# A change to a kernel

A Trainium2 kernel in Tile for eight cores. Each change is traced through the code before it is run; then its result is given, and at the end why.

## The inputs

From the reference program:

~~~python
kernel_name = 'mk_seq_postln_d1_jaxref_r4_d491ce'
~~~

The reference program's inputs, by name, type and shape, before any split over the cores:

~~~text
L0_attn_x: bfloat16 [2, 2048, 256]
L0_attn_Wq_w: bfloat16 [256, 256]
L0_attn_Wq_b: bfloat16 [256]
L0_attn_Wk_w: bfloat16 [256, 256]
L0_attn_Wk_b: bfloat16 [256]
L0_attn_Wv_w: bfloat16 [256, 256]
L0_attn_Wv_b: bfloat16 [256]
L0_attn_convq_w: bfloat16 [256, 256, 3]
L0_attn_convq_b: bfloat16 [256]
L0_attn_convk_w: bfloat16 [256, 256, 3]
L0_attn_convk_b: bfloat16 [256]
L0_attn_qproj_w: bfloat16 [256, 512]
L0_attn_qproj_b: bfloat16 [256]
L0_attn_kproj_w: bfloat16 [256, 512]
L0_attn_kproj_b: bfloat16 [256]
L0_attn_tau1_w: bfloat16 [512, 1, 3]
L0_attn_tau1_b: bfloat16 [512]
L0_attn_tau2_w: bfloat16 [16, 512, 1]
L0_attn_tau2_b: bfloat16 [16]
L0_attn_del1_w: bfloat16 [512, 1, 3]
L0_attn_del1_b: bfloat16 [512]
L0_attn_del2_w: bfloat16 [16, 512, 1]
L0_attn_del2_b: bfloat16 [16]
L0_attn_out_w: bfloat16 [256, 256]
L0_attn_out_b: bfloat16 [256]
L0_ffn_weight: bfloat16 [256, 256]
L0_ffn_bias: bfloat16 [256]
L0_ffn_delta_w: bfloat16 [256, 8]
L0_ffn_delta_act: bfloat16 [1]
~~~

## The kernel

This version passes the check below. Parts that the changes do not touch are left out, as marked.

~~~python
from concourse import mybir
import concourse.bass as bass
f32 = mybir.dt.float32
bf16 = mybir.dt.bfloat16
i32 = mybir.dt.int32
ACT = mybir.ActivationFunctionType
ALU = mybir.AluOpType
AX = mybir.AxisListType
L, D = 2048, 256
GROUPS = [list(range(8))]
UQ = 256
NU = 16
# ... lines 13 to 23 left out
def kernel(tc, ins, outs):
    nc = tc.nc
    I = {k.replace("L0_attn_", "").replace("L0_ffn_", "f_"): v for k, v in ins.items()}
    out = outs[0]
    x = I["x"]
    pid = nc.partition_id()
    a_ = nc.snap(pid // 4)
    g_ = nc.snap(pid % 4)
    dr = nc.dram_tensor("gates", [8, 32, 512], bf16)
    with tc.tile_pool(name="sb", bufs=1) as sb, tc.tile_pool(
        name="wk", bufs=2
    ) as wk, tc.tile_pool(name="ps", bufs=1, space=bass.MemoryType.PSUM) as ps:
        def psA(shape, dt=f32):
            return ps.tile(shape, dt, name="psA", tag="A", bufs=2)
        def psB(shape, dt=f32):
# ... lines 39 to 54 stand in the diff
        nc.scalar.dma_start(out=P_sb[64:128, :], in_=I["kproj_w"][:, :])
        nc.scalar.dma_start(out=P_sb[0:64, :], in_=I["qproj_w"][:, :])
        for n, e in (("k", nc.sync), ("q", nc.scalar)):
            C_sb[n] = sb.tile([128, 2, 768], bf16, name="C_" + n)
            e.dma_start(
                out=C_sb[n][:], in_=I["conv%s_w" % n].rearrange("(oc p) i j -> p oc (i j)", p=128)
            )
        for n in ("k", "q"):
            W_sb[n] = sb.tile([128, 2, 256], bf16, name="W_" + n)
            nc.sync.dma_start(
                out=W_sb[n][:], in_=I["W%s_w" % n].rearrange("(ic p) c -> p ic c", p=128)
            )
        ident = sb.tile([128, 128], bf16, name="ident")
        zero = sb.tile([128, 512], bf16, name="zero")
        nc.vector.memset(zero[:], 0.0)
        nc.vector.memset(ident[:], 1.0)
        nc.gpsimd.affine_select(
            out=ident[:], in_=ident[:], compare_op=ALU.is_equal, fill=0.0, base=0,
            pattern=[[-1, 128]], channel_multiplier=1,
        )
        b1 = sb.tile([128, 8], bf16, name="b1")
        for k, n in enumerate(("tau1_b", "del1_b")):
            nc.gpsimd.dma_start(
                out=b1[:, 4 * k : 4 * k + 4].rearrange("p (cc par) -> p cc par", cc=2),
                in_=I[n].rearrange("(cc p par) -> p cc par", cc=2, p=128),
            )
        Wt2 = sb.tile([32, 512], bf16, name="Wt2")
        nc.gpsimd.dma_start(out=Wt2[0:16, :], in_=I["tau2_w"].rearrange("h c one -> h (c one)"))
        nc.gpsimd.dma_start(out=Wt2[16:32, :], in_=I["del2_w"].rearrange("h c one -> h (c one)"))
        b2 = sb.tile([32, 1], bf16, name="b2")
        nc.gpsimd.dma_start(out=b2[0:16, :], in_=I["tau2_b"].rearrange("(h one) -> h one", one=1))
        nc.gpsimd.dma_start(out=b2[16:32, :], in_=I["del2_b"].rearrange("(h one) -> h one", one=1))
        bqk = {}
        for n, e in (("k", nc.gpsimd), ("q", nc.sync)):
            t = sb.tile([128, 2, 2], bf16, name="bb_" + n)
            e.dma_start(out=t[:, 0, :], in_=I["W%s_b" % n].rearrange("(ic p) -> p ic", p=128))
            e.dma_start(out=t[:, 1, :], in_=I["conv%s_b" % n].rearrange("(ic p) -> p ic", p=128))
            pb = sb.tile([128, 1], bf16, name="pb_" + n)
            for half in range(2):
                e.dma_start(
                    out=pb[64 * half : 64 * half + 64, :],
                    in_=I["%sproj_b" % n].rearrange("(h one) -> h one", one=1),
                )
            bqk[n] = (t, pb)
        Wv_sb = sb.tile([64, 256], bf16, name="Wv_sb")
        nc.sync.dma_start(out=Wv_sb[:], in_=I["Wv_w"][:, :])
        ow_sb = sb.tile([128, 2, 256], bf16, name="ow_sb")
        fw_sb = sb.tile([128, 2, 256], bf16, name="fw_sb")
        dw_sb = sb.tile([128, 2, 8], bf16, name="dw_sb")
# ... lines 104 to 110 stand in the diff
            nc.sync.dma_start(out=fw_sb[:], in_=I["f_weight"].rearrange("(oc p) c -> p oc c", p=128))
            nc.sync.dma_start(out=dw_sb[:], in_=I["f_delta_w"].rearrange("(oc p) c -> p oc c", p=128))
            nc.sync.dma_start(
                out=da_sb[:], in_=I["f_delta_act"].rearrange("(a b) -> a b", a=1).to_broadcast([128, 1])
            )
            nc.sync.dma_start(
                out=ob_sb[:], in_=I["out_b"].rearrange("(a b) -> a b", a=1).to_broadcast([128, 256])
            )
# ... lines 119 to 125 stand in the diff
                    "one p qb c -> (one p) qb c"
                ),
            )
# ... lines 129 to 136 stand in the diff
            QX = sb.tile([128, 2, 2048], bf16, name="QX")
            KX = sb.tile([128, 2, 2048], bf16, name="KX")
            scl = sb.tile([32, 1], f32, name="scl")
            nc.vector.memset(scl[:], 0.5)
            nc.vector.memset(scl[0:16, :], 0.125)
            W2T = sb.tile([128, 8, 32], bf16, name="W2T")
            nc.vector.memset(W2T[:], 0.0)
            cb = {n: sb.tile([128, 1], f32, name="cb_" + n) for n in "qk"}
            for n in "qk":
                nc.vector.memset(cb[n][:], 0.0)
            for b in (32, 96):
                nc.vector.memset(cb["q"][b : b + 16], 1.0)
                nc.vector.memset(cb["q"][b : b + 1], 0.0)
# ... lines 150 to 159 stand in the diff
                for n in range(4):
                    for cc in range(2):
                        nc.tensor.transpose(
                            pt[:, cc, 128 * n : 128 * n + 128],
                            x_sb[:, 4 * g4 + n, 128 * cc : 128 * cc + 128],
# ... lines 165 to 171 stand in the diff
            xo = sb.tile([128, 2, 514], bf16, name="xo")
            nc.vector.tensor_copy(xo[:], xT[:, :, bass.ds(g_ * 512 + 1, 514)])
            b1f = sb.tile([128, 8], f32, name="b1f")
            nc.vector.tensor_copy(b1f[:], b1[:])
            b2h = sb.tile([32, 1], f32, name="b2h")
# ... lines 177 to 194 stand in the diff
                nc.tensor.transpose(
                    pt[:, i, :], Wt2[:, cc * 256 + par : cc * 256 + 256 : 2], ident[0:32, 0:32]
                )
            nc.vector.tensor_copy(W2T[:, 0:4, 0:16], pt[:, :, 0:16])
            nc.vector.tensor_copy(W2T[:, 4:8, 16:32], pt[:, :, 16:32])
            PT = sb.tile([128, 4, 128], bf16, name="PT")
# ... lines 201 to 207 stand in the diff
                pb_ = psB([128, 2, 3, 64])
                for qk, n in enumerate(("q", "k")):
                    hs = slice(64 * qk, 64 * qk + 64)
                    for j in range(3):
                        for oc in range(2):
                            nc.tensor.matmul(
                                pb_[:, qk, j, :],
                                lhsT=C_sb[n][:, oc, ic * 384 + j : ic * 384 + 384 : 3],
                                rhs=PT[:, 2 + oc, hs],
                                start=(oc == 0), stop=(oc == 1 and j != 1),
                            )
                        if j == 1:
                            nc.tensor.matmul(
                                pb_[:, qk, j, :], lhsT=ident[:], rhs=PT[:, ic, hs], start=False, stop=True
                            )
                nc.vector.tensor_copy(Bh[:, ic], pb_[:])
                nc.vector.tensor_tensor(Bl[:, ic], pb_[:], Bh[:, ic], op=ALU.subtract)
            Ah = sb.tile([128, 2, 2, 3, 64], bf16, name="Ah")
            Al = sb.tile([128, 2, 2, 3, 64], bf16, name="Al")
            def foldA(cc):
                pa_ = psB([128, 2, 192])
                for qk, n in enumerate(("q", "k")):
                    k = 0
                    for ic in range(2):
                        for bt in (Bh, Bl):
                            nc.tensor.matmul(
                                pa_[:, qk, :], lhsT=W_sb[n][:, ic, 128 * cc : 128 * cc + 128],
                                rhs=bt[:, ic, qk].rearrange("p j h -> p (j h)"),
                                start=(k == 0), stop=(k == 3),
                            )
                            k += 1
                nc.vector.tensor_copy(Ah[:, cc].rearrange("p a j h -> p a (j h)"), pa_[:])
                nc.vector.tensor_tensor(
# ... lines 241 to 257 stand in the diff
            nc.vector.tensor_scalar(td[:], tg[:], scl[:], scl[:], op0=ALU.mult, op1=ALU.add)
            with tc.collective(replica_groups=GROUPS, shared_outs=[dr[:]], sems=1) as cc_:
                (recv,) = cc_.sems
                inc = cc_.remote_dma_broadcast_einops(dr[:], td[:], remote_sem=recv, repeat="R p f -> S R p f")
                cc_.wait_inc(recv, inc, acquire=[dr[:]])
            tb = sb.tile([128, 2, 512], bf16, name="tb")
# ... lines 264 to 274 stand in the diff
                    ident[:].rearrange("q (ap hh d) -> q ap hh d", hh=2, d=16),
                )
            btot, bed = {}, {}
            def biases(n):
# ... lines 279 to 298 stand in the diff
                nc.vector.tensor_copy(bc[:, 0:4], pbz[:])
                nc.vector.tensor_copy(bc[:, 4:5], pbias[:])
                tot = sb.tile([128, 1], f32, name="btot_" + n)
                nc.vector.tensor_reduce(tot[:], bc[:], axis=AX.X, op=ALU.add)
                btot[n], bed[n] = tot, bc
# ... lines 304 to 314 stand in the diff
                                t0 = 512 * (2 * pair + half) + j + 1
                                nc.tensor.matmul(
                                    pp[64 * half : 64 * half + 64, :], lhsT=at[:, cc, qk, j, :],
                                    rhs=xT[:, cc, t0 : t0 + 512], start=(k == 0), stop=(k == 11),
                                )
                            k += 1
                return pp
            def edge(n, pair, pp):
                if pair == 0:
                    nc.vector.tensor_tensor(pp[0:64, 0:1], pp[0:64, 0:1], bed[n][0:64, 0:1], op=ALU.subtract)
                else:
                    nc.vector.tensor_tensor(
                        pp[64:128, 511:512], pp[64:128, 511:512], bed[n][64:128, 2:3], op=ALU.subtract
                    )
            def kpieces(pair, pp):
                edge("k", pair, pp)
                nc.scalar.activation(hi["k"][:, pair], pp[:], ACT.Identity, bias=btot["k"][:])
# ... lines 332 to 351 stand in the diff
                e.tensor_tensor(qf[:, pair, cs], qp[:, pair, cs], tb[:, pair, cs], op=ALU.mult)
                nc.scalar.copy(hi["q"][:, pair, cs], qf[:, pair, cs])
                e.tensor_tensor(lo["q"][:, pair, cs], qf[:, pair, cs], hi["q"][:, pair, cs], op=ALU.subtract)
            def qrep(pair, ch):
                cs = slice(256 * ch, 256 * ch + 256)
                for p in range(2):
                    pq = psB([128, 2, 256])
                    for half in range(2):
                        for m, t in enumerate((hi, lo)):
                            nc.tensor.matmul(
                                pq[:, half], lhsT=sel[:, m, half, p, :], rhs=t["q"][:, pair, cs],
                                start=(m == 0), stop=(m == 1),
                            )
                    dst = QX[:, p, 1024 * pair : 1024 * pair + 1024].rearrange("q (a b) -> q a b", a=2)[:, :, cs]
                    nc.scalar.activation(dst, pq[:], ACT.Identity, bias=cb["q"][:])
# ... lines 367 to 388 stand in the diff
                nc.gpsimd.memset(t[:], 0.0)
            VX = sb.tile([128, 16, 4, 32], bf16, name="VX")
            nc.gpsimd.memset(VX[:], 1.0)
# ... lines 392 to 401 stand in the diff
                    nc.tensor.transpose(pt[:, cc, :], Wv_sb[:, 128 * cc : 128 * cc + 128], ident[0:64, 0:64])
                nc.scalar.copy(WvT[:], pt[:])
            def vproj(hf):
                pv = psB([128, 8, 64])
                for n in range(8):
                    for cc in range(2):
                        t0 = 2 + 128 * (8 * hf + n)
                        nc.tensor.matmul(
                            pv[:, n, :], lhsT=xT[:, cc, t0 : t0 + 128], rhs=WvT[:, cc, :],
                            start=(cc == 0), stop=(cc == 1),
                        )
                nc.scalar.copy(
                    VX[:, 8 * hf : 8 * hf + 8, :, 0:16], pv[:].rearrange("p n (h d) -> p n h d", h=4)
                )
            def q1():
                pq1 = project("q", 1)
# ... lines 418 to 447 stand in the diff
                for qb in range(4):
                    nc.gpsimd.tensor_tensor(xres[:, qb], xr[:, qb], obf[:], op=ALU.add)
            sca = sb.tile([128, 17], f32, name="sca")
            scb = sb.tile([128, 17], f32, name="scb")
            rscb = sb.tile([128, 17], f32, name="rscb")
            wmul = sb.tile([128, 16], f32, name="wmul")
            fwf = sb.tile([128, 512], f32, name="fwf")
            def scales():
                nc.scalar.activation(sca[:, 0:16].rearrange("p (a b) -> p a b", a=2), dw_sb[:], ACT.Tanh, scale=4.0)
                nc.scalar.activation(sca[:, 16:17], da_sb[:], ACT.Tanh, scale=4.0)
                nc.scalar.activation(scb[:], sca[:], ACT.Exp, scale=0.34657359027997264)
                nc.scalar.activation(rscb[:], sca[:], ACT.Exp, scale=-0.34657359027997264)
                nc.gpsimd.tensor_scalar(wmul[:], scb[:, 0:16], scb[:, 16:17], None, op0=ALU.mult)
                nc.gpsimd.tensor_copy(fwf[:], fw_sb[:].rearrange("p a b -> p (a b)"))
            def quantise(dst, src, nb, inv_extra, mul_extra, e, sfx):
                am = wk.tile([128, nb], f32, name="am" + sfx)
                s3 = src.rearrange("p (b k) -> p b k", k=32)
                nc.vector.tensor_reduce(am[:], s3, axis=AX.X, op=ALU.max, apply_absolute_value=True)
                e.tensor_scalar(am[:], am[:], 1e-30, None, op0=ALU.max)
                pw = wk.tile([128, nb], f32, name="pw" + sfx)
# ... lines 468 to 470 left out
                iv = wk.tile([128, nb], f32, name="iv" + sfx)
                nc.vector.reciprocal(iv[:], pw[:])
                if len(inv_extra.shape) == 2 and inv_extra.shape[1] == 1:
                    e.tensor_scalar(iv[:], iv[:], inv_extra, 4.0, op0=ALU.mult, op1=ALU.mult)
                else:
                    nc.vector.scalar_tensor_tensor(iv[:], iv[:], 4.0, inv_extra, op0=ALU.mult, op1=ALU.mult)
                if mul_extra is not None:
                    e.tensor_tensor(pw[:], pw[:], mul_extra, op=ALU.mult)
                e.tensor_scalar(pw[:], pw[:], 0.25, None, op0=ALU.mult)
                xs = wk.tile([128, nb * 32], f32, name="xs" + sfx)
                e.tensor_tensor(
                    xs[:].rearrange("p (b k) -> p b k", k=32), s3,
                    iv[:].unsqueeze(2).to_broadcast([128, nb, 32]), op=ALU.mult,
                )
                e.tensor_scalar(xs[:], xs[:], 6.0, -6.0, op0=ALU.min, op1=ALU.max)
                yield
                mg = wk.tile([128, nb * 32], f32, name="mg" + sfx)
# ... lines 488 to 490 left out
                e.tensor_scalar(mg[:], mg[:], 1.0, 6291456.0, op0=ALU.max, op1=ALU.mult)
                e.tensor_tensor(xs[:], xs[:], mg[:], op=ALU.add)
                e.tensor_tensor(xs[:], xs[:], mg[:], op=ALU.subtract)
                e.tensor_tensor(
                    dst.rearrange("p (b k) -> p b k", k=32), xs[:].rearrange("p (b k) -> p b k", k=32),
                    pw[:].unsqueeze(2).to_broadcast([128, nb, 32]), op=ALU.mult,
                )
            fwq = sb.tile([128, 2, 256], bf16, name="fwq")
            fwT = sb.tile([128, 2, 256], bf16, name="fwT")
            wq = quantise(
                fwq[:].rearrange("p a b -> p (a b)"), fwf[:], 16, rscb[:, 0:16], wmul[:], nc.gpsimd, "w"
            )
            def fwt(dc):
                pt = psB([128, 2, 128], bf16)
                for oc in range(2):
                    nc.tensor.transpose(pt[:, oc, :], fwq[:, oc, 128 * dc : 128 * dc + 128], ident[:])
                nc.scalar.copy(fwT[:, dc, :].rearrange("p (a b) -> p a b", a=2), pt[:])
            Osb = {}
# ... lines 509 to 515 stand in the diff
                q0 = UQ * qs + 128 * qt
                b = 64 * hh
                tl = psA([128, 1024])
                for c in range(2):
                    k0 = 1024 * kh + 512 * c
                    nc.tensor.matmul(
                        tl[:, 512 * c : 512 * c + 512], lhsT=QX[b : b + 64, p, q0 : q0 + 128],
                        rhs=KX[b : b + 64, p, k0 : k0 + 512], start=True, stop=True,
                    )
                nc.vector.tensor_reduce(mx[:, qt, hh, kh : kh + 1], tl[:], axis=AX.X, op=ALU.max)
                if s == 3 and hh == 1:
# ... lines 527 to 529 left out
            def mpath(u):
                qs, p = divmod(u, 2)
                q0 = UQ * qs
                mn = mneg[u % 2]
                pm = psB([128, 256])
                for qt in range(2):
                    nc.tensor.matmul(
                        pm[:, 128 * qt : 128 * qt + 128], lhsT=mn[:, qt, :], rhs=ident[:], start=True, stop=True
                    )
                for hh in range(2):
                    r = 64 * hh + 32
                    nc.scalar.copy(QX[r : r + 1, p, q0 : q0 + UQ], pm[r : r + 1, :])
            Pt = {}
            def SB(j, c):
                u, s = divmod(j, 4)
                qs, p = divmod(u, 2)
                q0 = UQ * qs
                for hh in (1, 0) if c == 0 else (0, 1):
                    tl = psB([128, 2, UQ])
                    for kk in range(2):
                        kt = 4 * s + 2 * c + kk
                        b = 64 * hh
                        nc.tensor.matmul(
                            tl[:, kk, :], lhsT=KX[b : b + 64, p, 128 * kt : 128 * kt + 128],
                            rhs=QX[b : b + 64, p, q0 : q0 + UQ], start=True, stop=True,
                        )
                    pt_ = wk.tile([128, 2, UQ], bf16, name="Pt", bufs=12)
                    nc.scalar.activation(pt_[:], tl[:], ACT.Exp)
                    Pt[j, c, hh] = pt_
            def PV(j, c):
# ... lines 560 to 567 stand in the diff
                        q4 = 2 * hh + kk
                        nc.tensor.matmul(
                            po[32 * q4 : 32 * q4 + 32, :], lhsT=VX[:, kt, 2 * p + hh, :],
                            rhs=Pt[j, c, hh][:, kk, :], start=(kt < 2), stop=(kt >= 14),
                            skip_group_check=True,
# ... lines 573 to 602 stand in the diff
                ag = wk.tile([128, 2], f32, name="ag" + sfx)
                nc.vector.bn_aggr(ag[:], st[:])
                rs = wk.tile([128, 1], f32, name="rs" + sfx)
                nc.gpsimd.tensor_scalar(rs[:], ag[:, 1:2], 1e-5, None, op0=ALU.add)
                nc.gpsimd.tensor_tensor(rs[:], rs[:], mhalf[:], op=ALU.pow)
# ... lines 608 to 626 stand in the diff
                y1 = wk.tile([128, 256], f32, name="y1")
                e.tensor_scalar(y1[:], y[:], ag[:, 0:1], rs[:], op0=ALU.subtract, op1=ALU.mult)
                yield 2
                xq = wk.tile([128, 256], bf16, name="xq")
                for _ in quantise(xq[:], y1[:], 8, rscb[:, 16:17], None, e, "a"):
                    yield 2
                yb = wk.tile([128, 256], f32, name="yb")
                nc.gpsimd.tensor_tensor(yb[:], y1[:], fb_sb[:], op=ALU.add)
                yield 3
                pt_ = psB([128, 2, 128], bf16)
                for dc in range(2):
                    nc.tensor.transpose(pt_[:, dc, :], xq[:, 128 * dc : 128 * dc + 128], ident[:])
                xqT = wk.tile([128, 2, 128], bf16, name="xqT")
                nc.scalar.copy(xqT[:], pt_[:])
                yield 1
                pz = psB([128, 256])
                for dc in range(2):
                    nc.tensor.matmul(pz[:], lhsT=xqT[:, dc, :], rhs=fwT[:, dc, :], start=(dc == 0), stop=(dc == 1))
                z = wk.tile([128, 256], f32, name="z")
                nc.vector.tensor_tensor(z[:], pz[:], yb[:], op=ALU.add)
                ag, rs = ln_stats(z[:], "b")
                zo = wk.tile([128, 256], bf16, name="zo")
                e.tensor_scalar(zo[:], z[:], ag[:, 0:1], rs[:], op0=ALU.subtract, op1=ALU.mult)
                ev = wk.tile([128, 8, 256], bf16, name="ev")
# ... lines 651 to 653 left out
                    c_.wait_inc(rv, inc, acquire=[ev[:]])
                for b in range(2):
                    (nc.sync, nc.scalar)[b if qb == 3 else 0].dma_start(
                        out=out[b, 512 * qb : 512 * qb + 512, :].rearrange("(g p) c -> p g c", p=128),
                        in_=ev[:, 4 * b : 4 * b + 4, :],
                    )
            todo = {}
            def at(step, f, *args):
                todo.setdefault(step, []).append((f, args))
            def chain(step, gen):
# ... lines 664 to 673 stand in the diff
            at(5, qsplit, 1, 0, nc.gpsimd)
            at(7, qrep, 1, 0)
            at(9, qsplit, 1, 1, nc.gpsimd)
            at(11, qrep, 1, 1)
            at(12, owt, 0)
            at(13, owt, 1)
            at(14, resid)
            at(15, scales)
            at(16, next, wq, None)
            at(18, next, wq, None)
            at(22, fwt, 0)
            at(23, fwt, 1)
            LAG = 5
            last = 64 + LAG + 1
            i = 0
            while i <= last or any(k >= i for k in todo):
                j = i - LAG
                if i < 64:
                    SA(i, 0)
                if 0 <= j < 64:
                    SB(j, 0)
                if 0 <= j - 1 < 64:
                    PV(j - 1, 0)
                if i < 64:
                    SA(i, 1)
                if i % 4 == 0 and 4 <= i <= 64:
                    mpath(i // 4 - 1)
                if 0 <= j < 64:
# ... lines 702 to 711 stand in the diff
~~~

## The check

Each version is built for the chip and then run in the instruction-level simulator with its race detector on. The run must end, and the outputs must be finite and agree with the reference within bounds. A version can fail by a data race, a semaphore race, a deadlock, NaN or inf, wrong values, a read of memory that it has not written, or a refusal by the build. The simulator fills memory that was never written with NaN and refuses most reads of bytes that still belong to an earlier tile. Tile gives a tile its slot at its first write; tiles of one tag take their slots in the order in which the code first writes them, while other ready work may be reordered; a deadlock over slots is found when the kernel is built. The race detector takes semaphore waits and drains, with what follows from them, as order. Queue order serves between TensorE's matmuls and transposes, except in the row-tile case below; on another engine it does not order a compute instruction's write after an earlier compute instruction's read, whatever the distance. It also counts as data races, when nothing orders them, two engines on one PSUM bank and 32-partition quadrant, reads included; two matmuls from different row tiles of one tiling mode into one bank and quadrant; and two Pool instructions in which different Q7 cores both read or both write the same 16 partitions, the cores being counted from each operand's start partition. A wait on an engine's compute instruction covers its earlier compute instructions. Most reads of SBUF or PSUM bytes last written under another tensor's name are refused, padding included.

## Change 1, to the kernel above

~~~diff
--- before.py
+++ after.py
@@ -39,16 +39,16 @@
             return ps.tile(shape, dt, name="psB", tag="B", bufs=3)
         def psO(shape, dt=f32):
             return ps.tile(shape, dt, name="psO", tag="O", bufs=1)
+        wd = sb.tile([128, 2, 2, 6], bf16, name="wd")
+        for k, n in enumerate(("tau1_w", "del1_w")):
+            (nc.sync, nc.scalar)[k].dma_start(
+                out=wd[:, k], in_=I[n].rearrange("(cc p par) one j -> p cc (par one j)", cc=2, p=128)
+            )
         x_sb = sb.tile([128, 16, 256], bf16, name="x_sb")
         for q, e in enumerate((nc.sync, nc.scalar, nc.sync, nc.scalar)):
             e.dma_start(
                 out=x_sb[:, 4 * q : 4 * q + 4, :],
                 in_=x[0, 512 * q : 512 * q + 512, :].rearrange("(n p) c -> p n c", p=128),
-            )
-        wd = sb.tile([128, 2, 2, 6], bf16, name="wd")
-        for k, n in enumerate(("tau1_w", "del1_w")):
-            (nc.gpsimd, nc.sync)[k].dma_start(
-                out=wd[:, k], in_=I[n].rearrange("(cc p par) one j -> p cc (par one j)", cc=2, p=128)
             )
         C_sb, W_sb = {}, {}
         P_sb = sb.tile([128, 512], bf16, name="P_sb")
@@ -104,7 +104,7 @@
         da_sb = sb.tile([128, 1], bf16, name="da_sb")
         ob_sb = sb.tile([128, 256], bf16, name="ob_sb")
         fb_sb = sb.tile([128, 256], bf16, name="fb_sb")
-        bv_sb = sb.tile([64, 4], bf16, name="bv_sb")
+        bv_sb = sb.tile([128, 2], bf16, name="bv_sb")
         xr = sb.tile([128, 4, 256], bf16, name="xr")
         def late_loads():
             nc.sync.dma_start(out=ow_sb[:], in_=I["out_w"].rearrange("(oc p) c -> p oc c", p=128))
@@ -119,7 +119,7 @@
             nc.sync.dma_start(
                 out=fb_sb[:], in_=I["f_bias"].rearrange("(a b) -> a b", a=1).to_broadcast([128, 256])
             )
-            nc.sync.dma_start(out=bv_sb[:], in_=I["Wv_b"].rearrange("(r p) -> p r", p=64))
+            nc.sync.dma_start(out=bv_sb[:], in_=I["Wv_b"].rearrange("(r p) -> p r", p=128))
             nc.sync.dma_start(
                 out=xr[:],
                 in_=x.rearrange("one (qb g p) c -> (one g) p qb c", g=4, p=128)[bass.ds(g_, 1)].rearrange(
@@ -129,8 +129,15 @@
         E = mybir.EngineType
         with tc.manual_schedule(engines={E.PE, E.Activation, E.DVE, E.Pool}):
             warm = psO([128, 512])
-            for _ in range(10):
-                nc.tensor.matmul(warm[:], lhsT=zero[:, 0:128], rhs=zero[:], start=True, stop=True)
+            def dummies(n, t):
+                for _ in range(n):
+                    nc.tensor.matmul(
+                        t[:, 256:512], lhsT=zero[:, 0:128], rhs=zero[:, 0:256],
+                        start=True, stop=True, skip_group_check=True,
+                    )
+            gdum = sb.tile([1, 1], bf16, name="gdum")
+            nc.scalar.activation(gdum[:], zero[0:1, 0:1], ACT.Gelu)
+            dummies(14, warm)
             xT = sb.tile([128, 2, 2052], bf16, name="xT")
             nc.vector.memset(xT[:, :, 0:2], 0.0)
             nc.vector.memset(xT[:, :, 2050:2052], 0.0)
@@ -150,10 +157,10 @@
                 nc.vector.memset(cb["k"][b : b + 1], 1.0)
             sel = sb.tile([128, 4, 2, 2, 128], bf16, name="sel")
             nc.gpsimd.memset(sel[:], 0.0)
-            dg = sb.tile([128, 24, 128], bf16, name="dg")
+            dg = sb.tile([128, 18, 128], bf16, name="dg")
             wdf = sb.tile([128, 24], f32, name="wdf")
             nc.vector.tensor_copy(wdf[:], wd[:].rearrange("p a b c -> p (a b c)"))
-            for i in range(24):
+            for i in range(18):
                 nc.vector.tensor_scalar(dg[:, i, :], ident[:], wdf[:, i : i + 1], None, op0=ALU.mult)
             for g4 in range(4):
                 pt = psB([128, 2, 512], bf16)
@@ -165,7 +172,8 @@
                             ident[:],
                         )
                 dst = xT[:, :, 2 + 512 * g4 : 2 + 512 * g4 + 512]
-                if g4 % 2:
+                dummies(2, warm)
+                if g4 != 1:
                     nc.scalar.copy(dst, pt[:])
                 else:
                     nc.vector.tensor_copy(dst, pt[:])
@@ -177,18 +185,29 @@
             nc.vector.tensor_scalar(b2h[:], b2[:], 0.5, None, op0=ALU.mult)
             gl = sb.tile([128, 8, 512], bf16, name="gl")
             pg = psO([32, 512])
-            def conv(i):
+            def conv_pe(i):
                 pd = psA([128, 512])
                 for j in range(3):
                     nc.tensor.matmul(
                         pd[:], lhsT=dg[:, 3 * i + j, :], rhs=xo[:, (i // 2) % 2, j : j + 512],
                         start=(j == 0), stop=(j == 2),
                     )
-                nc.scalar.activation(gl[:, i, :], pd[:], ACT.Gelu, bias=b1f[:, i : i + 1])
-            def w2(i):
-                nc.tensor.matmul(pg[:], lhsT=W2T[:, i, :], rhs=gl[:, i, :], start=(i == 0), stop=(i == 7))
-            conv(0)
-            conv(1)
+                return pd
+            def conv_ew(i, e):
+                acc = sb.tile([128, 512], f32, name="acc%d" % i)
+                cc = (i // 2) % 2
+                e.tensor_scalar(acc[:], xo[:, cc, 0:512], wdf[:, 3 * i : 3 * i + 1], None, op0=ALU.mult)
+                for j in (1, 2):
+                    e.scalar_tensor_tensor(
+                        acc[:], xo[:, cc, j : j + 512], wdf[:, 3 * i + j : 3 * i + j + 1], acc[:],
+                        op0=ALU.mult, op1=ALU.add,
+                    )
+                return acc
+            def gelu(i, t):
+                nc.scalar.activation(gl[:, i, :], t[:], ACT.Gelu, bias=b1f[:, i : i + 1])
+            def w2(i, first, last):
+                nc.tensor.matmul(pg[:], lhsT=W2T[:, i, :], rhs=gl[:, i, :], start=first, stop=last)
+            c6 = conv_ew(6, nc.vector)
             pt = psB([128, 4, 32], bf16)
             for i in range(4):
                 cc, par = i // 2, i % 2
@@ -201,7 +220,20 @@
             pt = psB([128, 4, 128], bf16)
             for k in range(4):
                 nc.tensor.transpose(pt[:, k, :], P_sb[:, 128 * k : 128 * k + 128], ident[:])
+            c7 = conv_ew(7, nc.vector)
             nc.vector.tensor_copy(PT[:], pt[:])
+            gelu(0, conv_pe(0))
+            gelu(1, conv_pe(1))
+            gelu(2, conv_pe(2))
+            w2(0, True, False)
+            gelu(3, conv_pe(3))
+            gelu(6, c6)
+            w2(1, False, False)
+            gelu(4, conv_pe(4))
+            w2(2, False, False)
+            gelu(5, conv_pe(5))
+            w2(3, False, False)
+            gelu(7, c7)
             Bh = sb.tile([128, 2, 2, 3, 64], bf16, name="Bh")
             Bl = sb.tile([128, 2, 2, 3, 64], bf16, name="Bl")
             def foldB(ic):
@@ -241,17 +273,12 @@
                     Al[:, cc].rearrange("p a j h -> p a (j h)"), pa_[:],
                     Ah[:, cc].rearrange("p a j h -> p a (j h)"), op=ALU.subtract,
                 )
-            for i in range(2, 8):
-                conv(i)
-                w2(i - 2)
-                if i == 3:
-                    foldB(0)
-                if i == 4:
-                    foldB(1)
-                if i == 6:
-                    foldA(0)
-            w2(6)
-            w2(7)
+            foldB(0)
+            for i in (6, 4, 5, 7):
+                w2(i, False, i == 7)
+            foldB(1)
+            foldA(0)
+            foldA(1)
             tg = sb.tile([32, 512], f32, name="tg")
             nc.scalar.activation(tg[:], pg[:], ACT.Tanh, bias=b2h[:], scale=0.5)
             td = sb.tile([32, 512], bf16, name="td")
@@ -264,11 +291,10 @@
             for pair in range(2):
                 for half in range(2):
                     src = dr[bass.ds(a_ * 4 + (2 * pair + half), 1), bass.ds(g_ * 4, 4), :]
-                    (nc.sync, nc.scalar)[half].dma_start(
+                    (nc.sync, nc.gpsimd)[half].dma_start(
                         out=tb[64 * half : 64 * half + 64, pair, :],
                         in_=src.rearrange("one h t -> (one h) t").unsqueeze(1).to_broadcast([4, 16, 512]),
                     )
-            foldA(1)
             for s, r0 in ((2, 0), (2, 16), (3, 48), (0, 0), (0, 48), (1, 16)):
                 nc.vector.tensor_copy(
                     sel[:, s].rearrange("q a p (hh r) -> q (a p) hh r", hh=2)[:, :, :, r0 : r0 + 16],
@@ -279,20 +305,20 @@
                 qk = "qk".index(n)
                 bt_, pbias = bqk[n]
                 pbz = psB([128, 4])
-                for half in range(2):
-                    o = pbz[64 * half : 64 * half + 64]
-                    for j in range(3):
-                        k = 0
-                        for ic in range(2):
-                            for bt in (Bh, Bl):
+                for j in range(3):
+                    k = 0
+                    for ic in range(2):
+                        for bt in (Bh, Bl):
+                            for half in range(2):
                                 nc.tensor.matmul(
-                                    o[:, j : j + 1], lhsT=bt[:, ic, qk, j, :], rhs=bt_[:, 0, ic : ic + 1],
-                                    start=(k == 0), stop=(k == 3),
+                                    pbz[64 * half : 64 * half + 64, j : j + 1], lhsT=bt[:, ic, qk, j, :],
+                                    rhs=bt_[:, 0, ic : ic + 1], start=(k == 0), stop=(k == 3),
                                 )
-                                k += 1
-                    for oc in range(2):
+                            k += 1
+                for oc in range(2):
+                    for half in range(2):
                         nc.tensor.matmul(
-                            o[:, 3:4], lhsT=PT[:, 2 + oc, 64 * qk : 64 * qk + 64],
+                            pbz[64 * half : 64 * half + 64, 3:4], lhsT=PT[:, 2 + oc, 64 * qk : 64 * qk + 64],
                             rhs=bt_[:, 1, oc : oc + 1], start=(oc == 0), stop=(oc == 1),
                         )
                 bc = sb.tile([128, 5], f32, name="bc_" + n)
@@ -304,11 +330,12 @@
             hi = {n: sb.tile([128, 2, 512], bf16, name="hi_" + n) for n in "qk"}
             lo = {n: sb.tile([128, 2, 512], bf16, name="lo_" + n) for n in "qk"}
             qp = sb.tile([128, 2, 512], f32, name="qp")
-            def project(n, pair):
+            def project(n, pair, ccs=(0, 1), pp=None):
                 qk = "qk".index(n)
-                pp = psB([128, 512])
-                k = 0
-                for cc in range(2):
+                if pp is None:
+                    pp = psB([128, 512])
+                k = 6 * ccs[0]
+                for cc in ccs:
                     for at in (Ah, Al):
                         for j in range(3):
                             for half in range(2):
@@ -332,20 +359,31 @@
                 nc.vector.scalar_tensor_tensor(
                     lo["k"][:, pair], pp[:], btot["k"][:], hi["k"][:, pair], op0=ALU.add, op1=ALU.subtract
                 )
-            def krep(pair):
+            def krep(pair, p, pool, half_ev):
+                pk = [psB([128, 512]) for _ in range(2)] if pool == "B" else psA([128, 2, 512])
+                for m, t in enumerate((hi, lo)):
+                    for half in range(2):
+                        hb = slice(64 * half, 64 * half + 64)
+                        nc.tensor.matmul(
+                            pk[half][:] if pool == "B" else pk[:, half],
+                            lhsT=sel[hb, 2 + m, half, p, :], rhs=t["k"][hb, pair],
+                            start=(m == 0), stop=(m == 1),
+                        )
+                for half in range(2):
+                    dst = KX[:, p, 1024 * pair + 512 * half : 1024 * pair + 512 * half + 512]
+                    src = pk[half][:] if pool == "B" else pk[:, half]
+                    if half == half_ev:
+                        nc.vector.tensor_scalar(dst, src, cb["k"][:], None, op0=ALU.add)
+                    else:
+                        nc.scalar.activation(dst, src, ACT.Identity, bias=cb["k"][:])
+            def kdelta(pair):
                 for p in range(2):
-                    pk = psA([128, 2, 512])
-                    for half in range(2):
-                        for m, t in enumerate((hi, lo)):
-                            nc.tensor.matmul(
-                                pk[:, half], lhsT=sel[:, 2 + m, half, p, :], rhs=t["k"][:, pair],
-                                start=(m == 0), stop=(m == 1),
-                            )
-                    dst = KX[:, p, 1024 * pair : 1024 * pair + 1024].rearrange("q (a b) -> q a b", a=2)
-                    if p == 0:
-                        nc.scalar.activation(dst, pk[:], ACT.Identity, bias=cb["k"][:])
-                    else:
-                        nc.vector.tensor_scalar(dst, pk[:], cb["k"][:], None, op0=ALU.add)
+                    for hh in range(2):
+                        src = dr[bass.ds(a_ * 4 + 2 * pair, 2), bass.ds(g_ * 4 + (16 + 2 * p + hh), 1), :]
+                        (nc.sync, nc.gpsimd)[p if pair == 0 else 0].dma_start(
+                            out=KX[64 * hh + 33 : 64 * hh + 34, p, 1024 * pair : 1024 * pair + 1024],
+                            in_=src.rearrange("r one t -> one r t"),
+                        )
             qf = sb.tile([128, 2, 512], f32, name="qf")
             def qsplit(pair, ch, e):
                 cs = slice(256 * ch, 256 * ch + 256)
@@ -367,22 +405,17 @@
             pk0 = project("k", 0)
             biases("k")
             kpieces(0, pk0)
-            pk1 = project("k", 1)
-            kpieces(1, pk1)
-            krep(0)
-            krep(1)
-            for p in range(2):
-                for hh in range(2):
-                    src = dr[bass.ds(a_ * 4, 4), bass.ds(g_ * 4 + (16 + 2 * p + hh), 1), :]
-                    nc.sync.dma_start(
-                        out=KX[64 * hh + 33 : 64 * hh + 34, p, :], in_=src.rearrange("r one t -> one r t")
-                    )
             pq0 = project("q", 0)
+            krep(0, 0, "A", 1)
+            krep(0, 1, "A", 1)
+            kdelta(0)
             biases("q")
             edge("q", 0, pq0)
             nc.scalar.activation(qp[:, 0], pq0[:], ACT.Identity, bias=btot["q"][:])
+            pk1 = project("k", 1, (0,))
             qsplit(0, 0, nc.vector)
             qrep(0, 0)
+            project("k", 1, (1,), pk1)
             late_loads()
             mneg = [sb.tile([128, 2, 128], bf16, name="mneg%d" % i) for i in range(2)]
             for t in mneg:
@@ -392,10 +425,8 @@
             WvT = sb.tile([128, 2, 64], bf16, name="WvT")
             mhalf = sb.tile([128, 1], f32, name="mhalf")
             nc.gpsimd.memset(mhalf[:], -0.5)
-            selO = sb.tile([128, 2, 64], bf16, name="selO")
-            selL = sb.tile([128, 2, 64], bf16, name="selL")
-            nc.gpsimd.memset(selO[:], 0.0)
-            nc.gpsimd.memset(selL[:], 0.0)
+            selN = sb.tile([128, 34], bf16, name="selN")
+            nc.gpsimd.memset(selN[:], 0.0)
             def wvt():
                 pt = psB([128, 2, 64], bf16)
                 for cc in range(2):
@@ -418,30 +449,29 @@
                 edge("q", 1, pq1)
                 nc.scalar.activation(qp[:, 1], pq1[:], ACT.Identity, bias=btot["q"][:])
             def selectors():
-                for t, off in ((selO, 0), (selL, 16)):
-                    for p in range(2):
-                        for q4 in range(4):
-                            c0 = (2 * p + q4 // 2) * 16
-                            nc.gpsimd.affine_select(
-                                out=t[32 * q4 : 32 * q4 + 32, p, c0 : c0 + 16],
-                                in_=t[32 * q4 : 32 * q4 + 32, p, c0 : c0 + 16],
-                                compare_op=ALU.not_equal, fill=1.0, base=-off,
-                                pattern=[[-1, 16]], channel_multiplier=1,
-                            )
-            owT = sb.tile([64, 4, 256], bf16, name="owT")
-            def owt(oc):
-                pt = psB([64, 4, 128], bf16)
-                for r in range(4):
-                    nc.tensor.transpose(pt[:, r, :], ow_sb[:, oc, 64 * r : 64 * r + 64], ident[:])
-                nc.scalar.copy(owT[:, :, 128 * oc : 128 * oc + 128], pt[:])
+                for q4 in range(4):
+                    hh = q4 // 2
+                    rows = slice(32 * q4, 32 * q4 + 32)
+                    for c0, w, off in ((16 * hh, 16, 0), (32 + hh, 1, 16)):
+                        nc.gpsimd.affine_select(
+                            out=selN[rows, c0 : c0 + w], in_=selN[rows, c0 : c0 + w],
+                            compare_op=ALU.not_equal, fill=1.0, base=-off,
+                            pattern=[[-1, w]], channel_multiplier=1,
+                        )
+            owT = sb.tile([128, 2, 256], bf16, name="owT")
+            def owt(ch):
+                pt = psB([128, 2, 128], bf16)
+                for oc in range(2):
+                    nc.tensor.transpose(pt[:, oc, :], ow_sb[:, oc, 128 * ch : 128 * ch + 128], ident[:])
+                nc.scalar.copy(owT[:, ch, :].rearrange("p (a b) -> p a b", a=2), pt[:])
             obf = sb.tile([128, 256], f32, name="obf")
             xres = sb.tile([128, 4, 256], f32, name="xres")
             def resid():
                 pob = psB([128, 256])
-                for r in range(4):
+                for r in range(2):
                     nc.tensor.matmul(
-                        pob[:], lhsT=bv_sb[:, r : r + 1].to_broadcast([64, 128]), rhs=owT[:, r, :],
-                        start=(r == 0), stop=(r == 3),
+                        pob[:], lhsT=bv_sb[:, r : r + 1].to_broadcast([128, 128]), rhs=owT[:, r, :],
+                        start=(r == 0), stop=(r == 1),
                     )
                 nc.scalar.copy(obf[:], pob[:])
                 nc.gpsimd.tensor_tensor(obf[:], obf[:], ob_sb[:], op=ALU.add)
@@ -509,7 +539,7 @@
             def SA(i, hh):
                 u, s = divmod(i, 4)
                 qs, p = divmod(u, 2)
-                qt, kh = divmod(s, 2)
+                qt, kh = divmod(s, 2) if u else (s % 2, s // 2)
                 if s == 0 and hh == 0:
                     Osb["mx", u] = wk.tile([128, 2, 2, 2], f32, name="mx", bufs=3)
                 mx = Osb["mx", u]
@@ -560,8 +590,8 @@
                 u, s = divmod(j, 4)
                 qs, p = divmod(u, 2)
                 if s == 0 and c == 0:
-                    Osb["ps", u] = psO([128, UQ])
-                po = Osb["ps", u]
+                    Osb["ps", u] = psO([128, 512])
+                po = Osb["ps", u][:, 0:UQ]
                 for kk in range(2):
                     for hh in range(2):
                         kt = 4 * s + 2 * c + kk
@@ -573,30 +603,31 @@
                         )
                 if s == 3 and c == 1:
                     ob = wk.tile([128, UQ], bf16, name="Osb", bufs=3)
-                    nc.scalar.copy(ob[:], po[:])
+                    nc.scalar.copy(ob[:], po)
                     Osb["sb", u] = ob
             snd = {}
-            def norm(qs):
+            def norm(u):
+                qs, p = divmod(u, 2)
                 qb, h = divmod(qs, 2)
-                if h == 0:
-                    snd[qb] = wk.tile([64, 8, 128], bf16, name="snd")
-                pn = psB([64, 2, UQ])
-                for k, sl in enumerate((selO, selL)):
-                    for p in range(2):
-                        nc.tensor.matmul(
-                            pn[:, k, :], lhsT=sl[:, p, :], rhs=Osb["sb", 2 * qs + p][:],
-                            start=(p == 0), stop=(p == 1),
-                        )
-                rl = wk.tile([64, UQ], f32, name="rl")
-                nc.vector.reciprocal(rl[:], pn[:, 1, :])
+                if p == 0 and h == 0:
+                    snd[qb] = wk.tile([128, 8, 64], bf16, name="snd")
+                pn = psB([128, 2, 34])
+                for t in range(2):
+                    nc.tensor.matmul(
+                        pn[:, t, :], lhsT=Osb["sb", u][:, 128 * t : 128 * t + 128], rhs=selN[:],
+                        start=True, stop=True,
+                    )
+                rl = wk.tile([128, 2, 2], f32, name="rl")
+                nc.vector.reciprocal(rl[:], pn[:, :, 32:34])
                 nc.vector.tensor_tensor(
-                    snd[qb][:, 2 * h : 2 * h + 2, :],
-                    pn[:, 0, :].rearrange("p (a b) -> p a b", a=2),
-                    rl[:].rearrange("p (a b) -> p a b", a=2), op=ALU.mult,
-                )
-                (nc.vector if qs == 7 else nc.gpsimd).tensor_copy(
-                    snd[qb][:, 4 + 2 * h : 4 + 2 * h + 2, :], snd[qb][:, 2 * h : 2 * h + 2, :]
-                )
+                    snd[qb][:, 2 * h : 2 * h + 2, 32 * p : 32 * p + 32].rearrange("q t (h d) -> q t h d", h=2),
+                    pn[:, :, 0:32].rearrange("q t (h d) -> q t h d", h=2),
+                    rl[:].unsqueeze(3).to_broadcast([128, 2, 2, 16]), op=ALU.mult,
+                )
+                if p == 1:
+                    (nc.vector if u == 15 else nc.gpsimd).tensor_copy(
+                        snd[qb][:, 4 + 2 * h : 4 + 2 * h + 2, :], snd[qb][:, 2 * h : 2 * h + 2, :]
+                    )
             def ln_stats(y, sfx):
                 st = wk.tile([128, 6], f32, name="st" + sfx)
                 nc.vector.bn_stats(st[:], y)
@@ -608,19 +639,27 @@
                 return ag, rs
             def post(qb):
                 e = nc.vector if qb == 3 else nc.gpsimd
-                rc = wk.tile([64, 8, 128], bf16, name="rc")
+                rc = wk.tile([128, 8, 64], bf16, name="rc")
                 with tc.collective(replica_groups=GROUPS, shared_outs=[rc[:]], sems=1) as c_:
                     (rv,) = c_.sems
                     inc = c_.remote_dma_broadcast_einops(
                         rc[:], snd[qb][:], remote_sem=rv, rearrange="R p S t -> S p R t"
                     )
                     c_.wait_inc(rv, inc, acquire=[rc[:]])
-                own = wk.tile([64, 4, 128], bf16, name="own")
-                e.tensor_copy(own[:], rc[:, bass.ds(a_ * 4, 4), :])
-                yield 4
+                own = wk.tile([128, 256], bf16, name="own")
+                e.tensor_copy(
+                    own[:].rearrange("p (r c) -> p r c", r=4), rc[:, bass.ds(a_ * 4, 4), :]
+                )
+                yield 3
+                pt_ = psB([128, 2, 128], bf16)
+                for ch in range(2):
+                    nc.tensor.transpose(pt_[:, ch, :], own[:, 128 * ch : 128 * ch + 128], ident[:])
+                oT = wk.tile([128, 2, 128], bf16, name="oT")
+                nc.scalar.copy(oT[:], pt_[:])
+                yield 1
                 ph = psB([128, 256])
-                for r in range(4):
-                    nc.tensor.matmul(ph[:], lhsT=own[:, r, :], rhs=owT[:, r, :], start=(r == 0), stop=(r == 3))
+                for ch in range(2):
+                    nc.tensor.matmul(ph[:], lhsT=oT[:, ch, :], rhs=owT[:, ch, :], start=(ch == 0), stop=(ch == 1))
                 y = wk.tile([128, 256], f32, name="y")
                 nc.vector.tensor_tensor(y[:], ph[:], xres[:, qb], op=ALU.add)
                 ag, rs = ln_stats(y[:], "a")
@@ -664,10 +703,19 @@
                 n = next(gen, None)
                 if n is not None:
                     at(step + n, chain, step + n, gen)
+            def k1a():
+                kpieces(1, pk1)
+            def k1b(p):
+                krep(1, p, "B", -1)
+                if p == 1:
+                    kdelta(1)
+            at(0, k1a)
             at(0, qsplit, 0, 1, nc.gpsimd)
-            at(1, wvt)
-            at(1, qrep, 0, 1)
-            at(2, vproj, 0)
+            at(1, k1b, 0)
+            at(1, k1b, 1)
+            at(2, wvt)
+            at(2, qrep, 0, 1)
+            at(3, vproj, 0)
             at(3, vproj, 1)
             at(4, selectors)
             at(4, q1)
@@ -702,10 +750,16 @@
                     SB(j, 1)
                 if 0 <= j - 1 < 64:
                     PV(j - 1, 1)
-                    if (j - 1) % 8 == 7:
-                        at(i + (j < 64), norm, (j - 1) // 8)
+                    if j < 64:
+                        dummies(1, Osb["ps", (j - 1) // 4])
+                    if (j - 1) % 4 == 3:
+                        at(i + (j < 64), norm, (j - 1) // 4)
                     if (j - 1) % 16 == 15:
                         at(i + (j < 64), lambda s, q: chain(s, post(q)), i + (j < 64), (j - 1) // 16)
+                elif i < 64:
+                    if i == 0:
+                        warm = psO([128, 512])
+                    dummies(8, warm)
                 for f, args in todo.pop(i, []):
                     f(*args)
                 i += 1
~~~

### Trace

1. Hunks in order.
- `wd` loads move ahead of `x_sb`, on sync and scalar.
- `bv_sb` becomes [128, 2]; its load uses p=128.
- `dummies(n, t)` writes `t[:, 256:512]` with `start=True`; `gdum` is new; `dg` shrinks to 18.
- Two dummies follow each x transpose group; the evacuation engines change.
- `conv` splits into `conv_pe` (tag A) and `conv_ew` (vector); the `w2` order changes.
- Folds move; `tb` loads use sync and gpsimd; `biases` interleaves halves.
- `project` can be split in two; `krep` uses 64-row slices and tag A or B; `kdelta` is per pair.
- `selN`, `owT` and `resid` get new shapes.
- `SA` permutes s for u=0; `PV` uses `psO([128, 512])`, columns 0:256.
- `norm` runs per unit u with transposed output; `post` gains a transpose.
- The loop adds dummies on `Osb["ps", ...]` and on a new `warm`.

2. Convolutions. Is any `dg` column missing? `conv_pe` runs for i=0..5, with highest index 3*5+2 = 17, inside 18. `conv_ew(6)` and `(7)` read `wdf` columns 18..23; `wdf` is 24 wide and copied from `wd` first. The `w2` order is 0,1,2,3,6,4,5,7, with start on 0 and stop on 7, and each `gl[:, i]` is produced by a `gelu` issued earlier. `acc` is f32, updated in place on vector with equal partition starts. This closes.

3. Tag O, one bank. The first `warm` is last written in the g4 loop, before `w2(0, True, False)` first writes `pg`. `tg` reads `pg` before the second `warm` is made at i=0. That one is written for i=0..5 (j-1 < 0), and PV(0,0) comes at i=6. No cycle over the slot arises. PSUM adds to 2*2 + 3 + 1 = 8 banks.

4. `biases`: does interleaving halves spoil a group? The halves are output partitions 0..63 and 64..127, which are quadrants 0,1 and 2,3. A start on one half clears only its own quadrants, and within a half the column groups stay sequential: j=0 stops before j=1 starts. Sound.

5. Split `project("k", 1)`. The first call does k=0..5 with start at k=0, `qrep(0, 0)` takes two more B slots, and the second call continues at `k = 6 * ccs[0]` = 6 up to 11, with stop at 11. Nothing else writes the bank of `pk1` between the two calls. `k1a` evacuates it at step 0. At most three B tiles are live: `pk1` and the two `pq`. No deadlock.

6. `krep` row tiles. `sel[hb, ...]` starts at partition 0 or 64, so halves 0 and 1 are different row tiles. Do they meet in one bank? With pool "A", `pk[:, half]` is 512 f32 = 2048 bytes, one bank each; with pool "B" there are two separate tiles. The identity layout q = 64a + 32p + 16hh + d confines half a's nonzero rows to its `hb`, so dropping the other 64 rows loses nothing.

7. KX coverage. u=0 now has (qt, kh) = (0,0), (1,0), (0,1), (1,1). At i=0,1 `SA` reads keys 0..1023, written by `krep(0, ...)` and `kdelta(0)`. At i=2 it reads 1024..2047, written by `k1b` at step 1 with `kdelta(1)` after it. QX queries 0..255 come from `qrep(0, 0)`; queries 256..511 come at step 2 and are used from i=8. Every byte is written before it is read, and Tile supplies the waits.

8. Dummies inside the attention loop. `PV` accumulates in `po = Osb["ps", u][:, 0:UQ]`, columns 0..255, with `start=(kt < 2)`. After `PV(j - 1, 1)` comes `dummies(1, Osb["ps", (j - 1) // 4])`, which writes columns 256..511 of the same tile, all 128 partitions, `start=True`. The tile is 512 f32 = 2048 bytes, exactly one bank. Do disjoint columns protect the open sums? The Trainium skill's PSUM page says a first matmul clears the written-bits of the whole 2 KiB bank over the quadrants it writes, whatever columns it covers, and that the next matmul without that flag then overwrites.

9. Run for u=0. At i=6, PV(0,0) with kt=0,1 starts, and PV(0,1) with kt=2,3 adds. The dummy follows (j=1 < 64) and clears the bits of columns 0..511 in all four quadrants; the data stay. At i=7, PV(1,0) with kt=4,5 has `start=False`, finds the bits clear and overwrites; kt=6,7 add. The dummy clears again. s=2 discards s=1, and s=3 discards s=2. At s=3, c=1, `nc.scalar.copy(ob[:], po)` therefore holds only kt=12..15, 512 of 2048 keys. `skip_group_check=True` on both matmuls suppresses a group check and does not restore the bits.

10. Middle and last trips. Units up to u=14 repeat this. For u=15, PV(60..63) run at i=66..69, where j=61..64. Dummies follow PV(60), PV(61) and PV(62) (j < 64) and not PV(63), which leaves the same last 512 keys. Numerator and denominator (the ones columns of VX) are truncated alike, so the reciprocal stays finite: no NaN, only softmax over a quarter of the keys.

11. Is there also a race on that bank? All the writers are full-row TensorE matmuls (K=128) in queue order. The scalar copy is a tracked same-bank access, so the s=3 dummy waits for it. No data race here.

12. `norm`. `pn` is [128 queries, 2, 34]. In each quadrant, `selN` rows 0..15 map V to columns 16hh.., and row 16 maps the sum to column 32+hh; this sums kk=0 and 1. `rl` is SBUF and `pn` the single PSUM input. `selN` is zeroed first, and `selectors` runs at step 4, before the first `norm` at i=10.

13. `post`. `own` has 4*64 = 256 channels; two transposes give `oT`, which matches `owT[:, ch]` and `bv_sb` with p=128. `snd` and `rc` are [128, 8, 64] on both sides. Legal.

14. Weighing. The build should accept the operands, and no deadlock or unordered access appears. The certain fault is step 9, met on every schedule: partial sums of each unit are replaced three times, giving finite outputs from a quarter of the keys. Forecast: wrong values. The remaining doubt is whether the simulator clears the full bank on a start, and whether the residual and norm hide the difference within the bounds.

Verdict before the run: it gives wrong values (chance of passing: 25 in 100).

### Result

The version produced NaN or inf.

~~~text
concourse.bass_interp.WorkerFailure: Worker process crashed during simulation: 1 (exit code 1), 2 (exit code 1), 3 (exit code 1), 4 (exit code 1), 5 (exit code 1), 6 (exit code 1), 7 (exit code 1), 8 (exit code 1)
Worker 1 raised bass_rust.NonfiniteError: rl_1145 has 3552 nonfinite elements, 43.359375%
(The other workers' errors are in this exception's `raised`, and on stderr.)
~~~

## Trying a fix

Step 9. The 8192 elements behind 43.359375% are `rl` broadcast to [128, 2, 2, 16], so 3552 means 222 bad reciprocals. Sums that lost keys 0..1535 likely underflow to zero against the full-row maximum. Loop dummies must leave the open bank's bits set.

~~~diff
--- before.py
+++ after.py
@@ -130,9 +130,9 @@
         with tc.manual_schedule(engines={E.PE, E.Activation, E.DVE, E.Pool}):
             warm = psO([128, 512])
-            def dummies(n, t):
+            def dummies(n, t, start=True):
                 for _ in range(n):
                     nc.tensor.matmul(
                         t[:, 256:512], lhsT=zero[:, 0:128], rhs=zero[:, 0:256],
-                        start=True, stop=True, skip_group_check=True,
+                        start=start, stop=True, skip_group_check=True,
                     )
             gdum = sb.tile([1, 1], bf16, name="gdum")
@@ -752,5 +752,5 @@
                     PV(j - 1, 1)
                     if j < 64:
-                        dummies(1, Osb["ps", (j - 1) // 4])
+                        dummies(1, Osb["ps", (j - 1) // 4], False)
                     if (j - 1) % 4 == 3:
                         at(i + (j < 64), norm, (j - 1) // 4)
~~~

Each unit's kt=0 and kt=1 matmuls start all four quadrants, so the first loop dummy finds columns 256..511 clear and writes zeros; later ones add zero. Columns 0..255 keep their bits and sum all 16 key tiles. Dummies on `warm` keep their start, so no stale NaN is added. No space or slot changes. The remaining risk is a second fault in `post` or in the transposed exchange, which this failure may have hidden. Chance of passing: 83 in 100.

The patched version passed the check.

The pass confirms that the start flag of the loop dummies was the fault: they still run, at the same places, and the open sums survive. It does not show that the sums underflowed, nor does the message print the broadcast shape that the try reads into it. The patch cures the fault and gives up no dummy, without being run on a chip. PSUM has no spare bank for the dummies: tags A, B and O take all eight.

## Why change 1 failed

The decisive rule is on the Trainium skill's PSUM page: a matmul with the first flag clears the written-bits, not the data, of the whole 2 KiB bank on every quadrant it writes. Before the change no dummy ran in the loop, so between a unit's own starting matmuls and its copy nothing cleared the bits in its bank.

On a chip the sums would be lost as well, since the page measured the whole-bank clearing on trn2; whether inf appears there is not run.

The trace in hindsight. Steps 8 and 9 reached the cause. Step 10 went wrong: "Numerator and denominator (the ones columns of VX) are truncated alike, so the reciprocal stays finite". It assumed a nonzero truncated sum.

The printed code does not bear that out. `SA` reduces the maximum over keys of both `kh` values, and `mpath` copies `mneg` into `QX` for the exponentials of `SB`; the lines that make `mneg`, by its name the negated maximum, are left out. If it is that, only the full sum is sure to hold a term near 1; the keys that remain need hold none, and a zero sum makes `reciprocal` inf before any output is compared. How far those scores lie below the maximum depends on the inputs, so inf was an open possibility that had to be weighed before the reciprocal was called finite.

Step 14 carried the finite outputs over from step 10 and so forecast wrong values.

To carry over. When filler matmuls go into a bank that holds an open accumulation, check their start flag against the whole bank on the quadrants they write, not against their columns. If partial sums are lost under a softmax, ask whether the kept keys include the maximum before calling the reciprocal finite.
